# A change to a kernel

A Trainium2 kernel in raw Bass. Each change is traced through the code before it is run; then its result is given, and at the end why.

## The inputs

The reference program's inputs, by name, type and shape:

~~~text
x: float32 [32, 128, 256]
ctx_1024: float32 [32, 128, 256]
mask_BxS2_bf1: bool [32, 128]
L0_xattn_ln1_g: float32 [256]
L0_xattn_ln1_b: float32 [256]
L0_xattn_ln2_g: float32 [256]
L0_xattn_ln2_b: float32 [256]
L0_xattn_ln3_g: float32 [256]
L0_xattn_ln3_b: float32 [256]
L0_xattn_a1_wq: float32 [256, 256]
L0_xattn_a1_wk: float32 [256, 256]
L0_xattn_a1_wv: float32 [256, 256]
L0_xattn_a1_wo: float32 [256, 256]
L0_xattn_a1_bo: float32 [256]
L0_xattn_a2_wq: float32 [256, 256]
L0_xattn_a2_wk: float32 [256, 256]
L0_xattn_a2_wv: float32 [256, 256]
L0_xattn_a2_wo: float32 [256, 256]
L0_xattn_a2_bo: float32 [256]
L0_xattn_ff_w1: float32 [256, 2048]
L0_xattn_ff_b1: float32 [2048]
L0_xattn_ff_w2: float32 [1024, 256]
L0_xattn_ff_b2: float32 [256]
L0_xattn_d_q1: float32 [1]
L0_xattn_d_k1: float32 [1]
L0_xattn_d_v1: float32 [1]
L0_xattn_d_w1: float32 [1]
L0_xattn_d_q2: float32 [1]
L0_xattn_d_k2: float32 [1]
L0_xattn_d_v2: float32 [1]
L0_xattn_d_w2: float32 [1]
L1_xattn_Wq: float32 [256, 1024]
L1_xattn_Wk: float32 [256, 1024]
L1_xattn_Wv: float32 [256, 1024]
L1_xattn_Wo: float32 [1024, 256]
L1_xattn_ln_gamma: float32 [256]
L1_xattn_ln_beta: float32 [256]
~~~

## The kernel

This version passes the check below. Parts that the changes do not touch are left out, as marked.

~~~python
from contextlib import ExitStack
import concourse.bass as bass
from concourse import mybir
ALU = mybir.AluOpType
ACT = mybir.ActivationFunctionType
F32 = mybir.dt.float32
BF16 = mybir.dt.bfloat16
U8 = mybir.dt.uint8
AX = mybir.AxisListType
P = 128
B = 32
D = 256
KD = D // P
H = 16
DH = D // H
HW = 64
# ... lines 17 to 19 left out
BANK = 512
# ... lines 21 to 24 left out
CONST = dict(ident=0, cos=128, sin=192, cosq=256, sinq=320, even=384, odd=385, magic=386, mhalf=387, low=388, high=389,
# ... lines 26 to 28 left out
def wait_from(eng, sem, count):
    if not isinstance(count, int) or count > 0:
        eng.wait_ge(sem, count)
def live(b, n=B):
    return not isinstance(b, int) or 0 <= b < n
def upto(count, most):
    return min(count, most) if isinstance(count, int) else count
# ... lines 36 to 45 left out
def quantised_attention(nc, sh, name, wq, wk, wv, wo, gcol, bcol, dcol, bias, ctx_dram, first_inputs, weights_in):
# ... lines 47 to 51 left out
    with stack:
        xs, ident, cst, col, row = sh.xs, sh.ident, sh.cst, sh.col, sh.row
        magic = cst[:, CONST["magic"]:CONST["magic"] + 1]
        stats = [sb(f"stats{i}", [P, 6]) for i in range(2)]
        mv = [sb(f"mv{i}", [P, 2]) for i in range(2)]
        rstd = [sb(f"rstd{i}", [P, 2]) for i in range(2)]
        xn = [sb(f"xn{i}", [P, D]) for i in range(2)]
        hT = [sb(f"hT{i}", [P, KD, P]) for i in range(2)]
        cT = [sb(f"cT{i}", [P, KD, P]) for i in range(2)] if ctx_dram is not None else None
        qkvm = [sb(f"qkvm{i}", [P, 3 * D]) for i in range(2)]
        low = sb("low", [P, 3 * D], BF16)
        qT = [sb(f"qT{i}", [P, KD, P], BF16) for i in range(2)]
        kT = [sb(f"kT{i}", [P, KD, 2, P], BF16) for i in range(2)]
# ... lines 65 to 70 left out
        rows = [sb(f"rows{i}", [P, 4, H]) for i in range(2)]
        o = [sb(f"o{i}", [P, D]) for i in range(2)]
        oT = [sb(f"oT{i}", [P, KD, P]) for i in range(2)]
        sc = sb("sc", [P, 8])
        bank_ln, bank_qk, bank_v, bank_o = sh.bank[0], sh.bank[1], sh.bank[2], sh.bank[7]
# ... lines 76 to 78 left out
        stats_ready = sem("stats_ready")
        rstd_ready = sem("rstd_ready")
        xn_ready = sem("xn_ready")
        xnT_done = sem("xnT_done")
        hT_ready = sem("hT_ready")
        ctx_in = [sem(f"ctx_in{i}") for i in range(2)]
        qk_done = sem("qk_done")
        v_done = sem("v_done")
        qkm_ready = sem("qkm_ready")
        vm_ready = sem("vm_ready")
        clip_ready = sem("clip_ready")
# ... lines 90 to 93 left out
        exp_ready = sem("exp_ready")
        row_ready = sem("row_ready")
        y_ready = sem("y_ready")
        yT_done = sem("yT_done")
        ym_ready = sem("ym_ready")
        pT_ready = sem("pT_ready")
        av_done = sem("av_done")
        o_ready = sem("o_ready")
        oT_done = sem("oT_done")
        oT_ready = sem("oT_ready")
        proj_done = sem("proj_done")
        biased = sem("biased")
# ... lines 106 to 112 stand in the diff
            if ctx_dram is None:
                return
            def step(t, r):
                b = t + 1
                if live(b):
                    wait_from(sp, v_done, b - 1)
                    sp.dma_start(cT[(r + 1) % 2][:, :, :].rearrange("p k t -> p (k t)"),
                                 ctx_dram[bass.ds(b * P, P), :]).then_inc(ctx_in[(r + 1) % 2], 16)
            pipeline(sp, step, FIRST, LAST, LOOP, UNROLL, ROUNDS)
        @block.vector
        def _(dve):
            dve.wait_ge(sh.consts_in, sh.CONSTS)
            d = col[:, dcol:dcol + 4]
            dve.reciprocal(sc[:, 0:3], d[:, 0:3]).then_inc(steps_ready, 1)
            dve.tensor_tensor(sc[:, 3:4], d[:, 0:1], d[:, 1:2], ALU.mult).then_inc(steps_ready, 1)
            dve.tensor_tensor(sc[:, 4:5], d[:, 2:3], d[:, 3:4], ALU.mult).then_inc(steps_ready, 1)
            dve.wait_ge(steps_ready, 3)
            dve.tensor_scalar(sc[:, 3:4], sc[:, 3:4], DH ** -0.5, None, ALU.mult).then_inc(steps_ready, 1)
            def step(t, r):
                b = t + 1
                if live(b):
                    p = (r + 1) % 2
                    dve.wait_ge(rstd_ready, 2 * b + 2)
# ... lines 136 to 155 stand in the diff
                        dve.wait_ge(scores_done, 4 * b + g + 1)
                        dve.tensor_reduce(mx[p][:, 4 * g:4 * g + 4],
                                          bank_s[g % 2][:, :].rearrange("q (h k) -> q h k", h=4),
                                          AX.X, ALU.max).then_inc(max_ready, 1)
                def subtract(g):
                    b, p = t - 1, (r - 1) % 2
                    if live(b):
                        dve.wait_ge(max_ready, 4 * b + g + 1)
                        if g == 0:
                            wait_from(dve, y_ready, 2 * (b - 1))
                        dve.tensor_tensor(e[p][:, 4 * g:4 * g + 4, :],
                                          bank_s[g % 2][:, :].rearrange("q (h k) -> q h k", h=4),
                                          mx[p][:, 4 * g:4 * g + 4, None].to_broadcast([P, 4, P]),
                                          ALU.subtract).then_inc(sub_ready, 1)
                def clip_probs(g):
                    b, p = t - 3, (r - 3) % 2
                    if live(b):
                        dve.wait_ge(ym_ready, 4 * b + g + 1)
                        if g == 0:
                            wait_from(dve, av_done, b - 1)
# ... lines 176 to 184 stand in the diff
                subtract(1)
                clip_probs(2)
                row_max(3)
                subtract(2)
                clip_probs(3)
                subtract(3)
                b = t
                if live(b):
                    p = r % 2
                    dve.wait_ge(qkm_ready, 2 * b + 2)
                    dve.wait_ge(vm_ready, b + 1)
                    wait_from(dve, ints_ready, 4 * b)
                    dve.tensor_scalar(low[:, :], qkvm[p][:, :], MAGIC, 127.0, ALU.subtract,
                                      ALU.min).then_inc(clip_ready, 1)
                    dve.wait_ge(clip_ready, b + 1)
                    wait_from(dve, scores_done, 4 * (b - 1))
                    dve.tensor_scalar(qT[p][:, :, :].rearrange("c m t -> c (m t)"), low[:, 0:D], -128.0, None,
                                      ALU.max).then_inc(ints_ready, 1)
                    for n, parity in enumerate(("even", "odd")):
                        c = CONST[parity]
                        dve.tensor_scalar(kT[p][:, :, n, :], low[:, D:2 * D].rearrange("c (m t) -> c m t", m=KD),
                                          -128.0, cst[:, c:c + 1], ALU.max, ALU.mult).then_inc(ints_ready, 1)
                    wait_from(dve, av_done, b - 3)
                    dve.tensor_scalar(v[r % 4][:, :], low[:, 2 * D:3 * D], -128.0, None,
                                      ALU.max).then_inc(ints_ready, 1)
                b = t + 2
                if live(b):
                    p = r % 2
                    if isinstance(b, int):
                        for s, n in first_inputs(b):
                            dve.wait_ge(s, n)
                    dve.bn_stats(stats[p][:, :], x_of(b)).then_inc(stats_ready, 1)
# ... lines 217 to 223 stand in the diff
                    dve.tensor_tensor(x_of(b), bank_v[:, 0:D], x_of(b), ALU.add).then_inc(resid_done, 1)
                b = t + 2
                if live(b):
                    dve.bn_aggr(mv[p][:, :], stats[p][:, :]).then_inc(stats_ready, 1)
            pipeline(dve, step, FIRST, LAST, LOOP, UNROLL, ROUNDS)
        @block.gpsimd
        def _(pool):
            pool.wait_ge(sh.consts_in, sh.CONSTS)
            def step(t, r):
                b = t - 2
                if live(b):
                    p = r % 2
                    pool.wait_ge(row_ready, 4 * b + 4)
                    wait_from(pool, yT_done, 4 * (b - 1))
                    for n in range(2):
                        hs = slice(8 * n, 8 * n + 8)
                        pool.tensor_tensor(y[p][:, hs, :], e[p][:, hs, :],
                                           rows[p][:, 3, hs, None].to_broadcast([P, 8, P]),
                                           ALU.mult).then_inc(y_ready, 1)
                b = t + 2
                if live(b):
                    p = r % 2
                    pool.wait_ge(stats_ready, 2 * b + 2)
                    wait_from(pool, xn_ready, b - 1)
                    pool.tensor_tensor(rstd[p][:, 0:1], mv[p][:, 1:2],
                                       cst[:, CONST["eps0"]:CONST["eps0"] + 1], ALU.add).then_inc(rstd_ready, 1)
                    pool.wait_ge(rstd_ready, 2 * b + 1)
                    pool.tensor_tensor(rstd[p][:, 1:2], rstd[p][:, 0:1],
                                       cst[:, CONST["mhalf"]:CONST["mhalf"] + 1], ALU.pow).then_inc(rstd_ready, 1)
                b = t + 1
                if live(b):
                    pool.wait_ge(xn_ready, b + 1)
                    pool.tensor_tensor(x_of(b), x_of(b), row[:, bias, :], ALU.add).then_inc(biased, 1)
            pipeline(pool, step, FIRST, LAST, LOOP, UNROLL, ROUNDS)
        @block.scalar
# ... lines 259 to 281 stand in the diff
                        act.wait_ge(yT_done, 4 * b + g + 1)
                        wait_from(act, pT_ready, 4 * (b - 1) + g + 1)
                        act.activation(ym[:, g, :], bank_t[g % 2][:, :], ACT.Identity,
                                       bias=magic, scale=1.0).then_inc(ym_ready, 1)
                def exponentials(n):
                    b, p = t - 1, (r - 1) % 2
                    if live(b):
                        act.wait_ge(sub_ready, 4 * b + 2 * n + 2)
                        es = e[p][:, 8 * n:8 * n + 8, :].rearrange("q h k -> q (h k)")
                        act.activation(es, es, ACT.Exp, scale=sc[:, 3:4]).then_inc(exp_ready, 1)
                def turned_output():
                    b, p = t - 4, r % 2
                    if live(b):
                        act.wait_ge(oT_done, b + 1)
                        wait_from(act, proj_done, b - 1)
                        act.activation(oT[p][:, :, :].rearrange("c k t -> c (k t)"), bank_o[:, D:2 * D],
                                       ACT.Copy).then_inc(oT_ready, 1)
                def turned_norm():
                    b, p = t + 1, (r + 1) % 2
                    if live(b):
                        act.wait_ge(xnT_done, b + 1)
                        wait_from(act, v_done, b - 1)
                        for n in range(KD):
                            act.activation(hT[p][:, n, :], bank_ln[:, n * P:(n + 1) * P], ACT.Identity,
# ... lines 306 to 318 stand in the diff
            for s, n in weights_in:
# ... lines 320 to 328 stand in the diff
                    for s in range(H):
                        h = s % 4 // 2 * 8 + s // 4 * 2 + s % 2
# ... lines 331 to 356 stand in the diff
                        if g == 0:
                            pe.wait_ge(ints_ready, 4 * b + 3)
                        wait_from(pe, sub_ready, 4 * b + g - 1)
                        q = slice(32 * g, 32 * g + 32)
                        for m in range(KD):
                            mm = pe.matmul(bank_s[g % 2][:, m * 2 * P:(m + 1) * 2 * P], qT[p][q, m, :],
                                           kT[p][q, m, :, :].rearrange("c n k -> c (n k)"), start=True, stop=True)
                        mm.then_inc(scores_done, 1)
                def transpose_probs(g):
                    b, p = t - 3, (r - 3) % 2
                    if live(b):
                        pe.wait_ge(y_ready, 2 * b + g // 2 + 1)
                        wait_from(pe, ym_ready, 4 * b + g - 1)
                        for n in range(4):
                            mm = pe.transpose(bank_t[g % 2][:, n * P:(n + 1) * P], y[p][:, 4 * g + n, :], ident)
                        mm.then_inc(yT_done, 1)
                def turn_output():
                    b, p = t - 4, r % 2
                    if live(b):
                        pe.wait_ge(o_ready, b + 1)
                        for n in range(KD):
# ... lines 378 to 384 stand in the diff
                        wait_from(pe, resid_done, b)
                        for k in range(KD):
                            mm = pe.matmul(bank_v[:, 0:D], oT[p][:, k, :], wo[:, k, :], start=(k == 0),
                                           stop=(k == KD - 1))
                        mm.then_inc(proj_done, 1)
                def turn_norm():
                    b, p = t + 1, (r + 1) % 2
                    if live(b):
                        pe.wait_ge(xn_ready, b + 1)
                        wait_from(pe, hT_ready, 2 * b)
                        for n in range(KD):
                            mm = pe.transpose(bank_ln[:, n * P:(n + 1) * P], xn[p][:, n * P:(n + 1) * P], ident)
# ... lines 397 to 411 stand in the diff
def gated_feed_forward(nc, sh, w1, w2, weights_in):
    stack = ExitStack()
    def sb(n, shape, dt=F32):
        return stack.enter_context(nc.sbuf_tensor(f"ff_{n}", shape, dt))
    def sem(n):
        return stack.enter_context(nc.semaphore(f"ff_{n}"))
    with stack:
        xs, ident, cst, col, row = sh.xs, sh.ident, sh.cst, sh.col, sh.row
        PAIRS, T2 = B // 2, 2 * P
        M = FF // P
        gcol, bcol, b1 = COLS["ln3_g"], COLS["ln3_b"], COLS["ff_b1"]
        stats = [sb(f"stats{i}", [P, 2, 6]) for i in range(2)]
        mv = [sb(f"mv{i}", [P, 2, 2]) for i in range(2)]
        rstd = [sb(f"rstd{i}", [P, 2, 2]) for i in range(2)]
        xn = [sb(f"xn{i}", [P, 2, D]) for i in range(2)]
        hT = [sb(f"hT{i}", [P, KD, T2]) for i in range(2)]
        gl = [sb(f"gl{i}", [P, T2]) for i in range(4)]
        gated = [sb(f"gated{i}", [P, M, T2]) for i in range(2)]
        bank_ln, bank_h, bank_y = sh.bank[0], sh.bank[1:5], sh.bank[5:7]
        stats_ready = sem("stats_ready")
        rstd_ready = sem("rstd_ready")
        xn_ready = sem("xn_ready")
        xnT_done = sem("xnT_done")
        hT_ready = sem("hT_ready")
# ... lines 436 to 439 left out
        biased = sem("biased")
        resid_done = sem("resid_done")
        def x_of(b):
            return xs[:, bass.ds(b * (2 * D), 2 * D)]
        FIRST, LAST, LOOP, UNROLL, ROUNDS = -2, PAIRS + 1, 3, 2, 5
        block = stack.enter_context(nc.Block())
        @block.vector
        def _(dve):
            def step(t, r):
                b = t + 1
                if live(b, PAIRS):
                    p = (r + 1) % 2
                    dve.wait_ge(rstd_ready, 2 * b + 2)
                    wait_from(dve, xnT_done, b - 1)
                    for u in range(2):
                        dve.tensor_scalar(xn[p][:, u, :], xs[:, bass.ds(b * (2 * D) + u * D, D)], mv[p][:, u, 0:1],
                                          rstd[p][:, u, 1:2], ALU.subtract, ALU.mult).then_inc(xn_ready, 1)
                b = t
                if live(b, PAIRS):
                    p = r % 2
                    wait_from(dve, down_done, b - 1)
                    for m in range(M):
                        dve.wait_ge(gelu_ready, M * b + m + 1)
                        dve.scalar_tensor_tensor(gated[p][:, m, :], bank_h[m % 4][:, T2:2 * T2],
                                                 col[:, b1 + m:b1 + m + 1], gl[m % 4][:, :], ALU.add,
                                                 ALU.mult).then_inc(gated_ready, 1)
                b = t + 2
                if live(b, PAIRS):
                    p = r % 2
                    for u in range(2):
                        dve.bn_stats(stats[p][:, u, :], xs[:, bass.ds(b * (2 * D) + u * D, D)]).then_inc(stats_ready, 1)
                    wait_from(dve, rstd_ready, 2 * (b - 1))
                    wait_from(dve, xn_ready, 2 * (b - 1))
                    dve.wait_ge(stats_ready, 4 * b + 2)
                b = t - 1
                if live(b, PAIRS):
                    dve.wait_ge(down_done, b + 1)
                    dve.wait_ge(biased, b + 1)
                    dve.tensor_tensor(x_of(b), bank_y[(r - 1) % 2][:, :], x_of(b), ALU.add).then_inc(resid_done, 1)
                b = t + 2
                if live(b, PAIRS):
                    for u in range(2):
                        dve.bn_aggr(mv[p][:, u, :], stats[p][:, u, :]).then_inc(stats_ready, 1)
            pipeline(dve, step, FIRST, LAST, LOOP, UNROLL, ROUNDS)
        @block.gpsimd
        def _(pool):
            def step(t, r):
                b = t + 2
                if live(b, PAIRS):
                    p = r % 2
                    pool.wait_ge(stats_ready, 4 * b + 4)
                    wait_from(pool, xn_ready, 2 * (b - 1))
                    pool.tensor_tensor(rstd[p][:, :, 0], mv[p][:, :, 1],
                                       cst[:, CONST["eps0"]:CONST["eps0"] + 1].to_broadcast([P, 2]),
                                       ALU.add).then_inc(rstd_ready, 1)
                    pool.wait_ge(rstd_ready, 2 * b + 1)
                    pool.tensor_tensor(rstd[p][:, :, 1], rstd[p][:, :, 0],
                                       cst[:, CONST["mhalf"]:CONST["mhalf"] + 1].to_broadcast([P, 2]),
                                       ALU.pow).then_inc(rstd_ready, 1)
                b = t + 1
                if live(b, PAIRS):
                    pool.wait_ge(xn_ready, 2 * b + 2)
                    x2 = x_of(b).rearrange("p (u d) -> p u d", u=2)
                    pool.tensor_tensor(x2, x2, row[:, None, ROWS["ff_b2"], :].to_broadcast([P, 2, D]),
                                       ALU.add).then_inc(biased, 1)
            pipeline(pool, step, FIRST, LAST, LOOP, UNROLL, ROUNDS)
        @block.scalar
        def _(act):
            def step(t, r):
                b = t
                if live(b, PAIRS):
                    for m in range(M):
                        act.wait_ge(up_done, M * b + m + 1)
                        wait_from(act, gated_ready, M * b + m - 3)
                        act.activation(gl[m % 4][:, :], bank_h[m % 4][:, 0:T2], ACT.Gelu,
                                       bias=col[:, b1 + M + m:b1 + M + m + 1], scale=1.0).then_inc(gelu_ready, 1)
                b = t + 1
                if live(b, PAIRS):
# ... lines 518 to 520 left out
                    for k in range(KD):
                        act.activation(hT[p][:, k, :], bank_ln[:, k * T2:(k + 1) * T2], ACT.Identity,
                                       bias=col[:, bcol + k:bcol + k + 1],
                                       scale=col[:, gcol + k:gcol + k + 1]).then_inc(hT_ready, 1)
            pipeline(act, step, FIRST, LAST, LOOP, UNROLL, ROUNDS)
        @block.tensor
        def _(pe):
            for s, n in weights_in:
                pe.wait_ge(s, n)
            def step(t, r):
                b = t
                if live(b, PAIRS):
                    p = r % 2
                    pe.wait_ge(hT_ready, 2 * b + 2)
                    for m in range(M):
                        wait_from(pe, gated_ready, M * b + m - 3)
                        for n, c in enumerate((FF + m * P, m * P)):
                            for k in range(KD):
                                mm = pe.matmul(bank_h[m % 4][:, n * T2:(n + 1) * T2], w1[:, k, c:c + P],
                                               hT[p][:, k, :], start=(k == 0), stop=(k == KD - 1))
                        mm.then_inc(up_done, 1)
                b = t + 1
                if live(b, PAIRS):
                    p = (r + 1) % 2
                    pe.wait_ge(xn_ready, 2 * b + 2)
                    wait_from(pe, hT_ready, 2 * b)
                    for k in range(KD):
                        for u in range(2):
                            mm = pe.transpose(bank_ln[:, k * T2 + u * P:k * T2 + (u + 1) * P],
                                              xn[p][:, u, k * P:(k + 1) * P], ident)
                    mm.then_inc(xnT_done, 1)
                b = t - 1
                if live(b, PAIRS):
                    p = (r - 1) % 2
                    pe.wait_ge(gated_ready, M * (b + 1))
                    wait_from(pe, resid_done, b - 1)
                    for u in range(2):
                        for m in range(M):
                            mm = pe.matmul(bank_y[p][:, u * D:(u + 1) * D], gated[p][:, m, u * P:(u + 1) * P],
                                           w2[:, m, :], start=(m == 0), stop=(m == M - 1))
                    mm.then_inc(down_done, 1)
            pipeline(pe, step, FIRST, LAST, LOOP, UNROLL, ROUNDS)
def rotary_attention(nc, sh, wq, wk, wv, wo, ctx_dram, maskT_dram, maskrow_dram, neg_dram, out, weights_in):
# ... lines 564 to 568 left out
    with stack:
        xs, ident, cst, row = sh.xs, sh.ident, sh.cst, sh.row
        KE = E // P
        HB = BANK // HW
        mask_u8 = sb("mask_u8", [P, B], U8)
        maskrow_u8 = sb("maskrow_u8", [3, B * P], U8)
        mcol = sb("mcol", [P, B])
        neg3 = sb("neg3", [3, 1])
        maskrow = sb("maskrow", [P, B * P], BF16)
        ones = sb("ones", [P, P], BF16)
        xc = [sb(f"xc{i}", [P, D]) for i in range(2)]
        xT = [sb(f"xT{i}", [P, KD, P]) for i in range(2)]
        cT = [sb(f"cT{i}", [P, KD, P]) for i in range(2)]
# ... lines 582 to 591 left out
        rows = [sb(f"rows{i}", [P, 2, H]) for i in range(2)]
        o = sb("o", [P, E])
        oT = sb("oT", [P, KE, P])
        z = [sb(f"z{i}", [P, D]) for i in range(2)]
        stats = sb("stats", [P, 6])
        mv = [sb(f"mv{i}", [P, 2]) for i in range(2)]
# ... lines 598 to 606 left out
        ctx_in = [sem(f"ctx_in{i}") for i in range(2)]
# ... lines 608 to 611 left out
        qk_done = sem("qk_done")
# ... lines 613 to 615 left out
        v_done = sem("v_done")
# ... lines 617 to 623 left out
        exp_ready = sem("exp_ready")
        row_ready = sem("row_ready")
        av_done = sem("av_done")
        o_ready = sem("o_ready")
        proj_done = sem("proj_done")
        z_ready = sem("z_ready")
        stats_ready = sem("stats_ready")
        rstd_ready = sem("rstd_ready")
        xn_ready = sem("xn_ready")
        fin_ready = sem("fin_ready")
        stored = [sem(f"stored{i}") for i in range(2)]
        def x_of(b):
            return xs[:, bass.ds(b * D, D)]
        S_TR, S_SC, S_AV, S_LN = 1, 2, 3, 4
        QK_T, P_T, O_T = 4, 4, 2
        def transposed(t):
            if isinstance(t, int):
                done = lambda k: min(max(t - k, 0), B)
# ... lines 642 to 650 left out
        def pair_count(b, r, parity):
            return (b - parity) // 2 * 16 + 16 if isinstance(b, int) else (b - parity) * 8 + 16
        FIRST, LAST, LOOP, UNROLL, ROUNDS = -1, B + S_LN + 2, 6, 4, 6
        block = stack.enter_context(nc.Block())
        @block.sync
        def _(sp):
# ... lines 657 to 660 left out
            def step(t, r):
                b = t + 1
                if live(b):
                    wait_from(sp, v_done, 2 * (b - 1))
                    sp.dma_start(cT[(r + 1) % 2][:, :, :].rearrange("p k t -> p (k t)"),
                                 ctx_dram[bass.ds(b * P, P), :]).then_inc(ctx_in[(r + 1) % 2], 16)
# ... lines 667 to 671 left out
            pipeline(sp, step, FIRST, LAST, LOOP, UNROLL, ROUNDS)
            for s in stored:
                sp.wait_ge(s, B // 2 * 16)
        @block.vector
        def _(dve):
# ... lines 677 to 681 left out
            dve.tensor_scalar(maskrow[0:3, :], maskrow_u8[:, :], 1.0, neg3[:, 0:1], ALU.subtract,
                              ALU.mult).then_inc(setup, 1)
            dve.wait_ge(setup, 4)
            def step(t, r):
                b = t + 1
                if live(b):
                    wait_from(dve, xT_done, b - 1)
                    dve.tensor_copy(xc[(r + 1) % 2][:, :], x_of(b)).then_inc(xc_ready, 1)
                b = t - S_AV
                if live(b):
                    p = (r - S_AV) % 2
                    dve.wait_ge(exp_ready, 2 * b + 2)
                    dve.tensor_reduce(rows[p][:, 0, :], e[p][:, :, :], AX.X, ALU.add).then_inc(row_ready, 1)
                    dve.wait_ge(row_ready, 2 * b + 1)
                    wait_from(dve, o_ready, 2 * (b - 1))
                    dve.reciprocal(rows[p][:, 1, :], rows[p][:, 0, :]).then_inc(row_ready, 1)
                b = t
                if live(b):
# ... lines 700 to 702 left out
                    dve.tensor_scalar(tabk[p][:, :, :].rearrange("p a d -> p (a d)"), cst[:, c:c + 2 * HW],
                                      mcol[:, bass.ds(b, 1)], None, ALU.mult).then_inc(tabk_ready, 1)
                def rope(n):
# ... lines 706 to 711 left out
                    dve.wait_ge(qk_done, 4 * b + n + 1)
# ... lines 713 to 715 left out
                    dve.tensor_tensor(r1[n % 2][:, :].rearrange("p (h d) -> p h d", h=HB),
                                      bank[:, :].rearrange("p (h d) -> p h d", h=HB),
                                      tab[:, None, 0, :].to_broadcast([P, HB, HW]), ALU.mult).then_inc(r1_ready, 1)
                    dve.tensor_tensor(r2[n % 2][:, :].rearrange("p (h i two) -> p h i two", h=HB, two=2),
                                      bank[:, :].rearrange("p (h i two) -> p h i two", h=HB, two=2)[:, :, :, ::-1],
                                      tab[:, 1, :].rearrange("p (i two) -> p i two", two=2)[:, None, :, :]
                                      .to_broadcast([P, HB, HW // 2, 2]), ALU.mult).then_inc(r2_ready, 1)
                def row_max(g):
                    b, p = t - S_SC, (r - S_SC) % 2
                    if live(b):
                        dve.wait_ge(scores_done, 4 * b + g + 1)
                        dve.tensor_reduce(mx[p][:, 4 * g:4 * g + 4],
                                          bank_s[g % 2][:, :].rearrange("q (h k) -> q h k", h=4),
                                          AX.X, ALU.max).then_inc(max_ready, 1)
# ... lines 730 to 750 left out
                if live(b):
                    p = (r - S_AV) % 2
                    for n in range(2):
                        dve.wait_ge(av_done, 2 * b + n + 1)
                        if n == 0:
                            dve.wait_ge(row_ready, 2 * b + 2)
                        dve.tensor_tensor(o[:, n * BANK:(n + 1) * BANK].rearrange("q (h d) -> q h d", h=HB),
                                          bank_p[2][:, :].rearrange("q (h d) -> q h d", h=HB),
                                          rows[p][:, 1, HB * n:HB * n + HB, None].to_broadcast([P, HB, HW]),
                                          ALU.mult).then_inc(o_ready, 1)
                b = t - S_AV
                if live(b):
                    p = (r - S_AV) % 2
                    dve.wait_ge(proj_done, b + 1)
                    wait_from(dve, xn_ready, b - 1)
                    dve.tensor_tensor(z[p][:, :], bank_x[:, 0:D], x_of(b), ALU.add).then_inc(z_ready, 1)
                    dve.wait_ge(z_ready, b + 1)
                    wait_from(dve, stats_ready, 2 * b)
                    dve.bn_stats(stats[:, :], z[p][:, :]).then_inc(stats_ready, 1)
                    dve.wait_ge(stats_ready, 2 * b + 1)
                b = t - S_LN
                if live(b):
                    p = (r - S_LN) % 2
                    dve.wait_ge(rstd_ready, 2 * b + 2)
                    if not isinstance(b, int) or b >= 2:
                        dve.wait_ge(stored[p], pair_count(b - 2, r, p))
                    dve.tensor_scalar(fin[p][:, :], z[p][:, :], mv[p][:, 0:1], rstd[p][:, 1:2],
                                      ALU.subtract, ALU.mult).then_inc(xn_ready, 1)
                b = t - S_AV
                if live(b):
                    dve.bn_aggr(mv[(r - S_AV) % 2][:, :], stats[:, :]).then_inc(stats_ready, 1)
            pipeline(dve, step, FIRST, LAST, LOOP, UNROLL, ROUNDS)
        @block.gpsimd
        def _(pool):
            def step(t, r):
                def rope_sum(n):
                    b, p = t, r % 2
                    if live(b):
# ... lines 789 to 791 left out
                        pool.tensor_tensor(roped[p][:, n % 2, half * BANK:(half + 1) * BANK], r1[n % 2][:, :],
                                           r2[n % 2][:, :], ALU.add).then_inc(rope_ready, 1)
# ... lines 794 to 796 left out
                if live(b):
                    p = (r - S_LN) % 2
                    pool.wait_ge(xn_ready, b + 1)
                    pool.tensor_tensor(fin[p][:, :], fin[p][:, :], row[:, ROWS["gamma"], :],
                                       ALU.mult).then_inc(fin_ready, 1)
                    pool.wait_ge(fin_ready, 2 * b + 1)
                    pool.tensor_tensor(fin[p][:, :], fin[p][:, :], row[:, ROWS["beta"], :],
                                       ALU.add).then_inc(fin_ready, 1)
                b = t - S_AV
                if live(b):
                    p = (r - S_AV) % 2
                    pool.wait_ge(stats_ready, 2 * b + 2)
                    wait_from(pool, xn_ready, b - 1)
                    pool.tensor_tensor(rstd[p][:, 0:1], mv[p][:, 1:2],
                                       cst[:, CONST["eps1"]:CONST["eps1"] + 1], ALU.add).then_inc(rstd_ready, 1)
                    pool.wait_ge(rstd_ready, 2 * b + 1)
                    pool.tensor_tensor(rstd[p][:, 1:2], rstd[p][:, 0:1],
                                       cst[:, CONST["mhalf"]:CONST["mhalf"] + 1], ALU.pow).then_inc(rstd_ready, 1)
            pipeline(pool, step, FIRST, LAST, LOOP, UNROLL, ROUNDS)
        @block.scalar
        def _(act):
            low = cst[:, CONST["low"]:CONST["low"] + 1]
            high = cst[:, CONST["high"]:CONST["high"] + 1]
            def step(t, r):
                def values(n):
                    b = t
                    if live(b):
                        act.wait_ge(v_done, 2 * b + n + 1)
                        if n == 0:
                            wait_from(act, av_done, 2 * (b - 3))
                        act.activation(v[r % 4][:, n * BANK:(n + 1) * BANK], bank_p[2][:, :],
                                       ACT.Copy).then_inc(v_ready, 1)
                def transposed_bank(n, use):
# ... lines 830 to 832 left out
                    if kind == "qk":
# ... lines 834 to 837 left out
                        if i < 2:
                            act.activation(qT[p][:, pieces, :].rearrange("c m t -> c (m t)"), bank[:, :],
                                           ACT.Copy).then_inc(t_read, 1)
                        else:
                            act.activation(kT[p][:, 0, pieces, :].rearrange("c m t -> c (m t)"), bank[:, :],
                                           ACT.Copy, scale=low).then_inc(k_odd, 1)
                            act.activation(kT[p][:, 1, pieces, :].rearrange("c m t -> c (m t)"), bank[:, :],
                                           ACT.Copy, scale=high).then_inc(t_read, 1)
                    elif kind == "p":
                        b = t - S_AV
                        if i == 0:
                            wait_from(act, av_done, 2 * b)
                        act.activation(pT[:, 4 * i:4 * i + 4, :].rearrange("k h q -> k (h q)"), bank[:, :],
                                       ACT.Copy).then_inc(t_read, 1)
                    else:
                        b = t - S_AV
                        if i == 0:
                            wait_from(act, proj_done, b)
                        act.activation(oT[:, 4 * i:4 * i + 4, :].rearrange("c m t -> c (m t)"), bank[:, :],
# ... lines 857 to 885 left out
        def _(pe):
# ... lines 887 to 889 left out
            def step(t, r):
                def project_qk(n):
                    b, p = t, r % 2
                    if not live(b):
                        return
                    w, src = ((wq, xT[p]), (wk, cT[p]))[n % 2]
                    half = n // 2 * BANK
                    if n == 0:
                        pe.wait_ge(xT_ready, b + 1)
                    if n == 1:
                        pe.wait_ge(ctx_in[p], pair_count(b, r, p))
                    wait_from(pe, r2_ready, 4 * b + n - 1)
                    for k in range(KD):
                        mm = pe.matmul(bank_p[n % 2][:, :], src[:, k, :], w[:, k, half:half + BANK],
                                       start=(k == 0), stop=(k == KD - 1))
                    mm.then_inc(qk_done, 1)
                def project_v(n):
                    b, p = t, r % 2
                    if not live(b):
                        return
                    wait_from(pe, v_ready, 2 * b + n)
                    wait_from(pe, o_ready, 2 * (b - S_AV))
                    for k in range(KD):
                        mm = pe.matmul(bank_p[2][:, :], cT[p][:, k, :], wv[:, k, n * BANK:(n + 1) * BANK],
                                       start=(k == 0), stop=(k == KD - 1))
                    mm.then_inc(v_done, 1)
                def scores(g):
# ... lines 917 to 924 left out
                    for n in range(4):
                        h = 4 * g + n
                        mm = pe.matmul(bank_s[g % 2][:, n * P:(n + 1) * P], qT[p][:, h // 2, :],
                                       kT[p][:, h % 2, h // 2, :], start=False, stop=(n == 3))
                    mm.then_inc(scores_done, 1)
                def transpose_bank(n, use):
# ... lines 931 to 933 left out
                    for j in range(4):
                        if kind == "qk":
# ... lines 936 to 939 left out
                            src = roped[p][:, i // 2, c:c + P]
                        elif kind == "p":
# ... lines 942 to 944 left out
                            src = e[p][:, 4 * i + j, :]
                        else:
# ... lines 947 to 949 left out
                            src = o[:, (4 * i + j) * P:(4 * i + j + 1) * P]
                        mm = pe.transpose(bank[:, j * P:(j + 1) * P], src, ident)
# ... lines 952 to 973 left out
                if live(b):
# ... lines 975 to 977 left out
                    for k in range(KD):
                        mm = pe.transpose(bank_x[:, k * P:(k + 1) * P], xc[(r + 1) % 2][:, k * P:(k + 1) * P], ident)
                    mm.then_inc(xT_done, 1)
                b = t - S_AV
                if live(b):
                    for n in range(2):
# ... lines 984 to 987 left out
                        for i in range(HB):
                            h = HB * n + i
                            mm = pe.matmul(bank_p[2][:, i * HW:(i + 1) * HW], pT[:, h, :],
# ... lines 991 to 997 left out
                    for k in range(KE):
                        mm = pe.matmul(bank_x[:, 0:D], oT[:, k, :], wo[:, k, :], start=(k == 0), stop=(k == KE - 1))
                    mm.then_inc(proj_done, 1)
            pipeline(pe, step, FIRST, LAST, LOOP, UNROLL, ROUNDS)
def build(nc, a, out, phases=("a1", "a2", "ff", "rot")):
    with ExitStack() as whole:
        sh = Shared()
        sh.bank = [whole.enter_context(nc.psum_tensor(f"bank{i}", [P, BANK], F32)) for i in range(8)]
# ... lines 1006 to 1021 left out
        sh.consts_in = whole.enter_context(nc.semaphore("consts_in"))
# ... lines 1023 to 1043 left out
        def first_inputs(b):
            return {0: [(x_in[0], 16)], XCHUNK: [(x_in[1], 16)]}.get(b, [])
# ... lines 1046 to 1074 left out
def layout(inputs):
# ... lines 1076 to 1081 left out
    rows = [l0["a1_bo"], l0["a2_bo"], l0["ff_b2"], l1["ln_gamma"], l1["ln_beta"]]
# ... lines 1083 to 1127 left out
~~~

## The check

Each version is built for the chip and then run in the instruction-level simulator with its race detector on. The run must end, and the outputs must be finite and agree with the reference within bounds. A version can fail by a data race, a semaphore race, a deadlock, NaN or inf, wrong values, a read of memory that it has not written, or a refusal by the build. The simulator fills memory that was never written with NaN and refuses most reads of bytes that still belong to an earlier tile. The race detector takes semaphore waits and drains, with what follows from them, as order. Queue order serves between TensorE's matmuls and transposes, except in the row-tile case below; on another engine it does not order a compute instruction's write after an earlier compute instruction's read, whatever the distance. It also counts as data races, when nothing orders them, two engines on one PSUM bank and 32-partition quadrant, reads included; two matmuls from different row tiles of one tiling mode into one bank and quadrant; and two Pool instructions in which different Q7 cores both read or both write the same 16 partitions, the cores being counted from each operand's start partition. A wait on an engine's compute instruction covers its earlier compute instructions. Most reads of SBUF or PSUM bytes last written under another tensor's name are refused, padding included.

## Change 1, to the kernel above

~~~diff
--- before.py
+++ after.py
@@ -106,7 +106,7 @@
         resid_done = sem("resid_done")
         def x_of(b):
             return xs[:, bass.ds(b * D, D)]
-        FIRST, LAST, LOOP, UNROLL, ROUNDS = -2, B + 4, 6, 4, 6
+        FIRST, LAST, LOOP, UNROLL, ROUNDS = -2, B + 5, 6, 4, 6
         block = stack.enter_context(nc.Block())
         @block.sync
         def _(sp):
@@ -136,20 +136,24 @@
                     wait_from(dve, xnT_done, b - 1)
                     dve.tensor_scalar(xn[p][:, :], x_of(b), mv[p][:, 0:1], rstd[p][:, 1:2],
                                       ALU.subtract, ALU.mult).then_inc(xn_ready, 1)
-                b = t - 2
-                if live(b):
-                    p = r % 2
-                    dve.wait_ge(exp_ready, 2 * b + 2)
-                    wait_from(dve, y_ready, 2 * (b - 1))
-                    dve.tensor_reduce(rows[p][:, 0, :], e[p][:, :, :], AX.X, ALU.add).then_inc(row_ready, 1)
-                    dve.wait_ge(row_ready, 4 * b + 1)
-                    dve.tensor_scalar(rows[p][:, 1, :], rows[p][:, 0, :], d[:, 3:4], None,
-                                      ALU.mult).then_inc(row_ready, 1)
-                    dve.wait_ge(row_ready, 4 * b + 2)
-                    dve.reciprocal(rows[p][:, 2, :], rows[p][:, 1, :]).then_inc(row_ready, 1)
-                    dve.wait_ge(row_ready, 4 * b + 3)
-                    dve.tensor_scalar(rows[p][:, 3, :], rows[p][:, 2, :], 0.0, None,
-                                      ALU.max).then_inc(row_ready, 1)
+                def denominators(n):
+                    b, p = t - 2, r % 2
+                    if not live(b):
+                        return
+                    src, dst = rows[p][:, max(n - 1, 0), :], rows[p][:, n, :]
+                    if n == 0:
+                        dve.wait_ge(exp_ready, 2 * b + 2)
+                        wait_from(dve, y_ready, 2 * (b - 1))
+                        ins = dve.tensor_reduce(dst, e[p][:, :, :], AX.X, ALU.add)
+                    else:
+                        dve.wait_ge(row_ready, 4 * b + n)
+                        if n == 1:
+                            ins = dve.tensor_scalar(dst, src, d[:, 3:4], None, ALU.mult)
+                        elif n == 2:
+                            ins = dve.reciprocal(dst, src)
+                        else:
+                            ins = dve.tensor_scalar(dst, src, 0.0, None, ALU.max)
+                    ins.then_inc(row_ready, 1)
                 def row_max(g):
                     b, p = t - 1, (r - 1) % 2
                     if live(b):
@@ -176,9 +180,13 @@
                         dve.tensor_scalar(pT[p][:, 4 * g:4 * g + 4, :].rearrange("k h q -> k (h q)"),
                                           ym[:, g, :], MAGIC, 255.0,
                                           ALU.subtract, ALU.min).then_inc(pT_ready, 1)
+                denominators(0)
                 row_max(0)
+                denominators(1)
                 clip_probs(0)
+                denominators(2)
                 row_max(1)
+                denominators(3)
                 subtract(0)
                 clip_probs(1)
                 row_max(2)
@@ -217,7 +225,7 @@
                     dve.wait_ge(stats_ready, 2 * b + 1)
                     wait_from(dve, rstd_ready, 2 * (b - 1))
                     wait_from(dve, xn_ready, b - 1)
-                b = t - 4
+                b = t - 5
                 if live(b):
                     dve.wait_ge(proj_done, b + 1)
                     dve.wait_ge(biased, b + 1)
@@ -259,23 +267,26 @@
         def _(act):
             act.wait_ge(steps_ready, 4)
             def step(t, r):
-                b = t - 4
-                if live(b):
-                    p = r % 2
-                    act.wait_ge(av_done, b + 1)
-                    wait_from(act, oT_done, b - 1)
-                    act.activation(o[p][:, :], bank_o[:, 0:D], ACT.Copy, scale=sc[:, 4:5]).then_inc(o_ready, 1)
-                b = t
-                if live(b):
-                    p = r % 2
-                    act.wait_ge(qk_done, b + 1)
-                    wait_from(act, clip_ready, b - 1)
-                    for n in range(2):
-                        act.activation(qkvm[p][:, n * D:(n + 1) * D], bank_qk[:, n * D:(n + 1) * D], ACT.Identity,
-                                       bias=magic, scale=sc[:, n:n + 1]).then_inc(qkm_ready, 1)
-                    act.wait_ge(v_done, b + 1)
-                    act.activation(qkvm[p][:, 2 * D:3 * D], bank_v[:, 0:D], ACT.Identity,
-                                   bias=magic, scale=sc[:, 2:3]).then_inc(vm_ready, 1)
+                def round_qk():
+                    b, p = t, r % 2
+                    if live(b):
+                        act.wait_ge(qk_done, b + 1)
+                        wait_from(act, clip_ready, b - 1)
+                        for n in range(2):
+                            act.activation(qkvm[p][:, n * D:(n + 1) * D], bank_qk[:, n * D:(n + 1) * D],
+                                           ACT.Identity, bias=magic, scale=sc[:, n:n + 1]).then_inc(qkm_ready, 1)
+                def round_v():
+                    b, p = t, r % 2
+                    if live(b):
+                        act.wait_ge(v_done, b + 1)
+                        act.activation(qkvm[p][:, 2 * D:3 * D], bank_v[:, 0:D], ACT.Identity,
+                                       bias=magic, scale=sc[:, 2:3]).then_inc(vm_ready, 1)
+                def scaled_output():
+                    b, p = t - 4, r % 2
+                    if live(b):
+                        act.wait_ge(av_done, b + 1)
+                        wait_from(act, oT_done, b - 1)
+                        act.activation(o[p][:, :], bank_o[:, 0:D], ACT.Copy, scale=sc[:, 4:5]).then_inc(o_ready, 1)
                 def round_probs(g):
                     b = t - 3
                     if live(b):
@@ -306,13 +317,16 @@
                                            bias=col[:, bcol + n:bcol + n + 1],
                                            scale=col[:, gcol + n:gcol + n + 1]).then_inc(hT_ready, 1)
                 round_probs(0)
-                turned_output()
+                round_qk()
                 round_probs(1)
+                round_v()
                 exponentials(0)
+                scaled_output()
                 round_probs(2)
                 turned_norm()
                 round_probs(3)
                 exponentials(1)
+                turned_output()
             pipeline(act, step, FIRST, LAST, LOOP, UNROLL, ROUNDS)
         @block.tensor
         def _(pe):
@@ -320,9 +334,35 @@
                 pe.wait_ge(s, n)
             pe.wait_ge(sh.consts_in, sh.CONSTS)
             def step(t, r):
-                b = t - 4
-                if live(b):
-                    p = r % 2
+                def project_qk():
+                    b, p = t, r % 2
+                    if not live(b):
+                        return
+                    pe.wait_ge(hT_ready, 2 * b + 2)
+                    wait_from(pe, qkm_ready, 2 * b)
+                    for n, (w, src) in enumerate(((wq, hT[p]), (wk, hT[p] if cT is None else cT[p]))):
+                        if n == 1 and cT is not None:
+                            pe.wait_ge(ctx_in[p], ctx_count(b, r))
+                        for m in range(KD):
+                            for k in range(KD):
+                                mm = pe.matmul(bank_qk[:, n * D + m * P:n * D + (m + 1) * P],
+                                               w[:, k, m * P:(m + 1) * P], src[:, k, :],
+                                               start=(k == 0), stop=(k == KD - 1))
+                    mm.then_inc(qk_done, 1)
+                def project_v():
+                    b, p = t, r % 2
+                    if not live(b):
+                        return
+                    kv = hT[p] if cT is None else cT[p]
+                    wait_from(pe, vm_ready, b)
+                    wait_from(pe, resid_done, b - 4)
+                    for k in range(KD):
+                        mm = pe.matmul(bank_v[:, 0:D], kv[:, k, :], wv[:, k, :], start=(k == 0), stop=(k == KD - 1))
+                    mm.then_inc(v_done, 1)
+                def apply_probs():
+                    b, p = t - 4, r % 2
+                    if not live(b):
+                        return
                     pe.wait_ge(pT_ready, 4 * b + 4)
                     pe.wait_ge(ints_ready, 4 * b + 4)
                     wait_from(pe, oT_ready, b)
@@ -331,26 +371,6 @@
                         mm = pe.matmul(bank_o[:, h * DH:(h + 1) * DH], pT[p][:, s, :],
                                        v[r % 4][:, h * DH:(h + 1) * DH], start=True, stop=True)
                     mm.then_inc(av_done, 1)
-                b = t
-                if live(b):
-                    p = r % 2
-                    kv = hT[p] if cT is None else cT[p]
-                    pe.wait_ge(hT_ready, 2 * b + 2)
-                    wait_from(pe, qkm_ready, 2 * b)
-                    for n, (w, src) in enumerate(((wq, hT[p]), (wk, kv))):
-                        if n == 1 and cT is not None:
-                            pe.wait_ge(ctx_in[p], ctx_count(b, r))
-                        for m in range(KD):
-                            for k in range(KD):
-                                mm = pe.matmul(bank_qk[:, n * D + m * P:n * D + (m + 1) * P],
-                                               w[:, k, m * P:(m + 1) * P], src[:, k, :],
-                                               start=(k == 0), stop=(k == KD - 1))
-                    mm.then_inc(qk_done, 1)
-                    wait_from(pe, vm_ready, b)
-                    wait_from(pe, resid_done, b - 4)
-                    for k in range(KD):
-                        mm = pe.matmul(bank_v[:, 0:D], kv[:, k, :], wv[:, k, :], start=(k == 0), stop=(k == KD - 1))
-                    mm.then_inc(v_done, 1)
                 def scores(g):
                     b, p = t - 1, (r - 1) % 2
                     if live(b):
@@ -378,7 +398,7 @@
                             mm = pe.transpose(bank_o[:, D + n * P:D + (n + 1) * P], o[p][:, n * P:(n + 1) * P], ident)
                         mm.then_inc(oT_done, 1)
                 def project_output():
-                    b, p = t - 4, r % 2
+                    b, p = t - 5, (r - 5) % 2
                     if live(b):
                         pe.wait_ge(oT_ready, b + 1)
                         pe.wait_ge(vm_ready, upto(b + 5, B))
@@ -397,15 +417,18 @@
                         mm.then_inc(xnT_done, 1)
                 scores(0)
                 transpose_probs(0)
-                turn_output()
+                project_output()
+                project_qk()
                 scores(1)
                 transpose_probs(1)
-                project_output()
+                project_v()
+                apply_probs()
                 scores(2)
                 transpose_probs(2)
                 turn_norm()
                 scores(3)
                 transpose_probs(3)
+                turn_output()
             def ctx_count(b, r):
                 return (b - r % 2) // 2 * 16 + 16 if isinstance(b, int) else (b - r % 2) * 8 + 16
             pipeline(pe, step, FIRST, LAST, LOOP, UNROLL, ROUNDS)
~~~

### Trace

1. The diff in order.
 - `LAST` goes from `B + 4` to `B + 5`.
 - DVE: the denominator block (b = t-2, `rows`, `row_ready`) becomes `denominators(0..3)`, spread among `row_max`, `clip_probs` and `subtract`.
 - DVE: the residual add (bank_v, `proj_done`, `biased`, `resid_done`) moves from `b = t - 4` to `b = t - 5`.
 - ACT: the head blocks become `round_qk`, `round_v` and `scaled_output`, called between the `round_probs` calls; `turned_output` goes last.
 - PE: the head blocks become `project_qk`, `project_v` and `apply_probs`, also interleaved. `project_output` moves to t-5 with `oT[(r-5)%2]` and comes before `project_qk`; `turn_output` goes last.

2. Range of steps. Is the last residual reached? Block 31 with `b = t - 5` falls at t = 36. The old bound 36 had its last block at t = 35 (b = t-4 = 31), so `LAST` acts as exclusive there, and 37 covers t = 36. The feed-forward bound `PAIRS + 1` = 17 with b = t-1 = 15 at t = 16 agrees. With LOOP 6, UNROLL 4, ROUNDS 6, the looped steps look like t = 6..29, where t-5 is 1..24, inside the live range. `pipeline` itself is left out.

3. `denominators`. Each n > 0 waits `row_ready` 4b+n, which is what stage n-1 brings it to: for b = 0, the values 1, 2, 3, and 4 at the end. Source and destination rows are n-1 and n, as before. Stage 0 overwrites `rows[p]` of block b-2 after `y_ready >= 2(b-1)`, so Pool's last reads of block b-2 are complete. The later `subtract` into the same `e[p]` follows the wait on `row_ready` 4b+1, which covers the reduce. Order closes, and the operands are unchanged SBUF ones.

4. `oT` and bank_o. `turned_output` at t writes `oT[r%2]` for block t-4 after `proj_done >= b-1` = t-5, meaning block t-6 of the same parity has been projected. `project_output` reads block t-5 at parity (r-5)%2 after `oT_ready >= t-4`, which block t-5's copy provides. `apply_probs(t-4)` writes bank_o after `oT_ready >= t-4`, so ACT's read of block t-5's turned half is over; block t-5's `scaled_output` came before that. `turn_output` waits `o_ready` b+1. No bank overlap there.

5. bank_qk and qkvm. `project_qk(t)` waits `qkm_ready >= 2t`, so both ACT reads of block t-1 are done. `round_qk` waits `clip_ready >= t-1`, covering the DVE read of qkvm for block t-2; `round_v`, later on ACT, follows that same wait. These close.

6. bank_v, ordering of accesses. `project_output(t-5)` waits `vm_ready >= upto(b + 5, B)` = t, so ACT has read values of block t-1, and `resid_done >= t-5`, so the residual of block t-6 has read the bank. Then `project_v(t)` writes the bank after `wait_from(pe, resid_done, b - 4)`, a count of t-4. The residual of block t-5 brings the count to exactly t-4. So the data hazard on bank_v is guarded: the DVE read of the projection ends before the values overwrite it. The Trainium skill's PSUM page asks for guarding by bank and quadrant, and this does so. The question left is whether that residual can be issued in time.

7. Progress, by hand. For t = 0..4, `resid_done` targets are -4..0, and `wait_from` skips integer counts that are not positive. At t = 5:
 - PE: scores(0), transpose_probs(0), `project_output` (b = 0), `project_qk` (b = 5), scores(1), transpose_probs(1), then `project_v` (b = 5), which waits `resid_done >= 1`.
 - The only printed `then_inc(resid_done, 1)` of this attention is on the DVE, in the `b = t - 5` block. Block 0 has it in step t = 5.
 - The DVE runs step 5 in its own order: xn, the interleaved helpers, the `b = t` integer block, `bn_stats` for t+2, and only then the residual for block 0.

8. Can the DVE reach that residual without `project_v(5)`? The `b = t` block comes first and has `dve.wait_ge(vm_ready, b + 1)`, that is 6. Only `round_v` increments `vm_ready`; block 5's makes it 6, after `act.wait_ge(v_done, b + 1)` = 6. The sixth `v_done` comes from `project_v(5)`, still waiting for `resid_done >= 1`. The ring is `project_v(5)` → residual(0) → DVE wait for `vm_ready` 6 → `round_v(5)` → `project_v(5)`.

9. Could the DVE be stuck even before that point? ACT's step 5 issues `round_v` before `round_probs(2)`. The DVE's `clip_probs(2)` for block 2 waits `ym_ready >= 4*2 + 3` = 11, given by that `round_probs(2)`. ACT is held at `round_v(5)`, so the DVE stops at `clip_probs(2)`, earlier still. The Trainium skill on PSUM says the ScalarE and VectorE queues are strict FIFO, so neither engine passes its held instruction.

10. Was the same ring present before? There the residual at step t was block t-4, so the count t-4 needed by `project_v(t)` came from block t-5 in DVE step t-1, before the wait on `vm_ready` of step t. The diff moves the residual one step later while `b - 4` in `project_v` stays. The count that used to come from the previous step now has to come from later in the same step.

11. Could an alternate route satisfy it? Pool's `biased` and PE's `proj_done` for block 0 can be complete; neither touches `resid_done`. The starting count would have to be nonzero for the wait to pass, and no printed line increments it otherwise.

12. Weighing. Steps 3 to 6 show no unordered access in what is printed. The ring of steps 7 to 9 depends on no timing: in either phase that runs `quantised_attention`, step t = 5 cannot finish on PE, ACT or DVE. The forecast is a deadlock at the first `project_v` with a positive `resid_done` target.

Verdict before the run: it deadlocks (chance of passing: 2 in 100).

### Result

The version deadlocked.

~~~text
DeadlockException: Deadlock detected!
simulate(): machine quiescent with 23 timeline(s) still parked — deadlock:
  core 0 I-1011: parked on SemWait { wait: SyncWait { sync_type: semaphore, id: 108, ant_name: Some("a1_stats_ready"), wait_mode: sem_ge_imm, wait_value: Some(16), wait_reg: None }, receive_overhead_ns: 8 }
  core 0 I-1276: parked on SemWait { wait: SyncWait { sync_type: semaphore, id: 116, ant_name: Some("a1_v_done"), wait_mode: sem_ge_imm, wait_value: Some(6), wait_reg: None }, receive_overhead_ns: 8 }
  core 0 I-1882: parked on SemWait { wait: SyncWait { sync_type: semaphore, id: 136, ant_name: Some("a1_resid_done"), wait_mode: sem_ge_imm, wait_value: Some(1), wait_reg: None }, receive_overhead_ns: 29 }
  core 0 I-2761: parked on SemWait { wait: SyncWait { sync_type: semaphore, id: 97, ant_name: Some("barrier_Pool_Activation_PE_DVE_SP_release"), wait_mode: sem_ge_imm, wait_value: Some(1), wait_reg: None }, receive_overhead_ns: 0 }
  core 0 I-323: parked on SemWait { wait: SyncWait { sync_type: semaphore, id: 121, ant_name: Some("a1_scores_done"), wait_mode: sem_ge_imm, wait_value: Some(19), wait_reg: None }, receive_overhead_ns: 7 }
[cut]
~~~

## Trying a fix

Steps 7 to 9 found this: `a1_resid_done` 1 is `project_v(5)` and `a1_v_done` 6 is `round_v(5)`; the message is cut. The residual must read `bank_v` before `project_v`, so it must precede `row_max(2)`, whose scores follow `project_v`. Lowering the count would let `project_v` overwrite the projection in `bank_v` before the residual reads it.

~~~diff
--- before.py
+++ after.py
@@ -190,4 +190,9 @@
                 subtract(0)
                 clip_probs(1)
+                b = t - 5
+                if live(b):
+                    dve.wait_ge(proj_done, b + 1)
+                    dve.wait_ge(biased, b + 1)
+                    dve.tensor_tensor(x_of(b), bank_v[:, 0:D], x_of(b), ALU.add).then_inc(resid_done, 1)
                 row_max(2)
                 subtract(1)
@@ -226,9 +231,4 @@
                     wait_from(dve, rstd_ready, 2 * (b - 1))
                     wait_from(dve, xn_ready, b - 1)
-                b = t - 5
-                if live(b):
-                    dve.wait_ge(proj_done, b + 1)
-                    dve.wait_ge(biased, b + 1)
-                    dve.tensor_tensor(x_of(b), bank_v[:, 0:D], x_of(b), ALU.add).then_inc(resid_done, 1)
                 b = t + 2
                 if live(b):
~~~

Before the new place the DVE needs only `round_probs(1)` and earlier work, none of which waits on `project_v`. `project_output` precedes `project_v` on PE, so `proj_done` arrives and the residual releases it. All counts and the `bank_v` guards stay. `bn_aggr` keeps its waits on `stats_ready`, `rstd_ready` and `xn_ready`. The remaining risk is a fault hidden behind the first stop, such as one in the left-out `pipeline` or in the longer tail. Chance of passing: 88 in 100.

The patched version passed the check.

The run confirms that with the residual ahead of `row_max(2)` the check ends clean; no chip ran the patched version. The patch cures the ring and adds no wait. What the change brought in stays: `project_v` waits for the residual of its own step, where it used to wait for that of the step before. "so it must precede `row_max(2)`" holds only while `scores(2)` stays behind `project_v`. "Steps 7 to 9 found this" takes in a wrong stop in step 9.

## Why change 1 failed

The ring that binds is shorter than the traced one. Before its residual the DVE must pass `row_max(2)`, which at t = 5 waits `scores_done` 4*4 + 2 + 1 = 19, and PE issues `scores(2)` only after `project_v(5)`. Before the change, the residual of step t-1 gave the count.

The message shows this second end: I-323 on `a1_scores_done` 19. I-1011 is likely Pool's wait for block 7, which follows from the ring.

The deciding rule is that an unmet wait holds all later work in its queue. The Trainium skill's PSUM page states strict FIFO for VectorE and program order for matmuls, so a chip would hang too (not run).

The trace in hindsight. The forecast of a deadlock was right. Step 7 decided it, with step 10 naming why the old kernel was safe.

Step 9 is false in "the DVE stops at `clip_probs(2)`": `row_max(2)` and `subtract(1)` come first, and the DVE parks at `row_max(2)`. Step 8's ring through `vm_ready` 6 is a real dependency, but the DVE never gets that far.

The doubt left in step 6, whether the residual can be issued in time, is settled: in the failing version it cannot, and in the patched version it can, with the same counts. Step 2's loop range rests on the left-out `pipeline`; the hang falls at t = 5.

To carry over. When a consumer stage is moved later in a software pipeline, recompute every wait on its semaphore, and check that the increment is issued ahead of any wait on work queued behind the waiting instruction.
